# A change to a kernel

A Trainium2 kernel in raw Bass. Each change is traced through the code before it is run; then its result is given, and at the end why.

## The inputs

From the reference program:

~~~python
kernel_name = 'mk_prb_d1_jaxref_r8_c2b5ee'
~~~

The reference program's inputs, by name, type and shape:

~~~text
L0_attn_x: float32 [16, 256, 128]
L0_attn_Wq: float32 [128, 128]
L0_attn_bq: float32 [128]
L0_attn_Wk: float32 [128, 128]
L0_attn_bk: float32 [128]
L0_attn_Wv: float32 [128, 128]
L0_attn_bv: float32 [128]
L0_attn_Wq2: float32 [128, 128]
L0_attn_bq2: float32 [128]
L0_attn_Wk2: float32 [128, 128]
L0_attn_bk2: float32 [128]
L0_attn_Wv2: float32 [128, 128]
L0_attn_bv2: float32 [128]
L0_attn_Wo: float32 [128, 128]
L0_attn_bo: float32 [128]
L0_attn_gamma: float32 [128]
L0_attn_beta: float32 [128]
L0_ffn_wg: float32 [64, 128]
L0_ffn_shared_w1: float32 [768, 128]
L0_ffn_shared_w2: float32 [128, 384]
L0_ffn_expert_w1: float32 [64, 768, 128]
L0_ffn_expert_w2: float32 [64, 128, 384]
~~~

## The kernel

This version passes the check below. Parts that the changes do not touch are left out, as marked.

~~~python
import concourse.bass as bass
from concourse import mybir
from contextlib import ExitStack
def at_least(engine, semaphore, count):
    if count > 0:
        engine.wait_ge(semaphore, count)
def block_kernel(nc, x, weights_d, vectors_d, shared_w, expert_w, const_d, out):
    fp32, fp16, bf16, i32 = mybir.dt.float32, mybir.dt.float16, mybir.dt.bfloat16, mybir.dt.int32
    ALU, ACT, AX = mybir.AluOpType, mybir.ActivationFunctionType, mybir.AxisListType
    P = 128
    B, L, D = x.shape
    T = B * L
    NT = T // P
    TB = L // P
    E = expert_w.shape[0]
    M = 4
    NG = E // M
    CAP, TOPK = 160, 8
    REST = CAP - P
    FC = expert_w.shape[2] // P // 3
    ROW = D + E
    H, DH = 16, D // 16
    EPS_LN, EPS_ATT, EPS_QK = 1e-5, 1e-3, 1e-6
    LOW = -3.0e38
    BEHIND = 23
    RB = 4
    NR = NT // RB
    HALF = NT // 2
    ROUTED, LATE = 4, 8
    EARLY = NT - NG - LATE
# ... lines 31 to 61 left out
    QUAD = 4
    ctx = ExitStack()
    with ctx:
        def sb(name, shape, dt=fp32):
            return ctx.enter_context(nc.sbuf_tensor(name, shape, dt))
        def sem(name):
            return ctx.enter_context(nc.semaphore(name))
        def dram(name, shape, dt=fp32):
            return nc.dram_tensor(name, shape, dt, kind="Internal").ap()
# ... lines 71 to 75 left out
        def const(width):
            nonlocal k
            k += width
            return cpack[:, k - width:k]
        ident, upper_f, before_f = const(P), const(P), const(P)
        earlier, head = const(P), const(P)
        slot_f = const(CAP)
        cols = const(8)
        block4 = const(M)
        jrow = const(M + 1)
        assert k == const_d.shape[1]
        upper = sb("upper", [P, P], bf16)
        slot = sb("slot", [P, CAP], fp16)
        ones, half = sb("ones", [P, P]), sb("half", [P, 8])
        zeros, betas = sb("zeros", [P, 1024]), sb("betas", [P, 1024])
        wpack = sb("wpack", [P, weights_d.shape[1]])
        wqT_s, wkT_s, wvT_s = (wpack[:, k * D:(k + 1) * D] for k in range(3))
        w2_s = wpack[:, 3 * D:6 * D].rearrange("p (k d) -> p k d", k=3)
        wo_s, wg_s = wpack[:, 6 * D:7 * D], wpack[:, 7 * D:7 * D + E]
# ... lines 95 to 127 left out
        gath = sb("gath", [P, 2, M + 1, ROW])
# ... lines 129 to 132 left out
        with ExitStack() as routing:
            diag = routing.enter_context(nc.sbuf_tensor("diag", [P, NT * (P + 1)], bf16))
            step = routing.enter_context(nc.sbuf_tensor("step", [P, NT, M, NT], bf16))
# ... lines 136 to 138 left out
        vrep, eq, dup_t = sb("vrep", [P, P]), sb("eq", [P, 2, P]), sb("dup_t", [P, P])
        dup, first_, vr = sb("dup", [P, 1]), sb("first", [P, 1]), sb("vr", [P, 1])
        u1, eu, f = (sb(n, [P, TB, 2 * D]) for n in ("u1", "eu", "f"))
        vT = sb("vT", [P, L])
        S_s, qk = sb("S_s", [P, D]), sb("qk", [P, TB, D])
        qks, rq = sb("qks", [P, TB, H]), sb("rq", [P, TB, H])
        o_s, oT_s = sb("o_s", [P, TB, D]), sb("oT_s", [P, L])
        st2, mv2 = sb("st2", [P, TB, 6]), sb("mv2", [P, NT, 2])
        var2, rstd2 = sb("var2", [P, NT]), sb("rstd2", [P, NT])
        yg, scrap = sb("yg", [P, TB, D]), sb("scrap", [P, 2])
        bank = [ctx.enter_context(nc.psum_tensor(f"bank{i}", [P, 512], fp32)) for i in range(8)]
        Y, X, A, AQ, AV = bank[3:8]
        s_const, s_w, s_vec, s_shw = sem("const_in"), sem("weights_in"), sem("vectors_in"), sem("shared_in")
        s_ident, s_wg = sem("ident_in"), sem("gate_weights_in")
        x_in = [sem(f"x_in{r}") for r in range(NR)]
        acc_set, pad_set, xn_out = [sem(f"acc_set{i}") for i in range(2)], sem("pad_set"), [sem(f"xn_out{r}") for r in range(NR)]
        gw_out = [sem(f"gw_out{h}") for h in range(len(gate_pieces))]
        cum_out = [sem(f"cum_out{r}") for r in range(NR)]
        cumL_in = [sem(f"cumL_in{k}") for k in range(2)]
        w_in = [[sem(f"expert_up{p}_{m}") for m in range(M)] for p in range(2)]
        wd_in = [[sem(f"expert_down{p}_{m}") for m in range(M)] for p in range(2)]
        g_in = [[sem(f"gathered{p}_{m}") for m in range(M + 1)] for p in range(2)]
        s_sc = [sem(f"scattered{m}") for m in range(M + 1)]
        acc_in = [[sem(f"acc_in{k}_{h}") for h in range(M)] for k in range(2)]
        out_sem = sem("out_done")
        half_set, zeros_set, betas_set, ones_set, cast_done, step_set, diag_set = (sem(n) for n in
            ("half_set", "zeros_set", "betas_set", "ones_set", "cast_done", "step_set", "diag_zeroed"))
        brep_done, fold_done = sem("brep_done"), sem("fold_done")
        stat_d, aggr_d, var_ready, rstd_ready, nb_ready, xn_ready, xb_ready = (sem(n) for n in
            ("stat_d", "aggregated", "var_ready", "rstd_ready", "nb_ready", "xn_ready", "xb_ready"))
        top_ready, left_ready, mask_ready = sem("top_ready"), sem("left_ready"), sem("mask_ready")
        topm_ready, lgm_ready, etop_ready, ex_ready, tsum_ready, wt_ready, gw_ready = (sem(n) for n in
            ("topm_ready", "logits_less_max", "exp_top_ready", "exp_ready", "tsum_ready", "wt_ready", "gw_ready"))
        diag_ready, bounds_done, within_full, cum0_done, qk0_full, qk0_done = (sem(n) for n in
            ("diag_ready", "bounds_done", "first_within_full", "cum0_done", "first_qk_full", "first_qk_done"))
        jb_done, hot_step, table_step, cnt_step, idx_ready = (sem(n) for n in
# ... lines 175 to 177 left out
        x_full, x_done, a_full, a_done, q_full, q_done, v_full, v_done, y_full, y_done = (sem(n) for n in
            ("x_full", "x_done", "a_full", "a_done", "q_full", "q_done", "v_full", "v_done", "y_full", "y_done"))
        h2_full, h1_full, si_done, ac_done = sem("h2_full"), sem("h1_full"), sem("silu_done"), sem("act_done")
        xr_done, wr_step, wrest_done = sem("rest_rows_copied"), sem("wrest_step"), sem("wrest_done")
        vrep_ready, dup_step, idxr_ready = sem("vrep_ready"), sem("dup_step"), sem("idx_rest_ready")
        eu_ready, f_ready, qk_ready, qks_step, rq_ready = (sem(n) for n in
            ("eu_ready", "f_ready", "qk_product", "qks_step", "rq_ready"))
        y_stat, y_aggr, var2_ready, rstd2_ready, yg_ready, res_done = (sem(n) for n in
            ("y_stat", "y_aggr", "var2_ready", "rstd2_ready", "yg_ready", "res_done"))
        sum_done, fin_done = sem("sum_done"), sem("fin_done")
        block = ctx.enter_context(nc.Block())
        xr = x.rearrange("b (j p) d -> p (b j) d", p=P)
        xng_x = xng[0:T, 0:D].rearrange("(p n) d -> p n d", n=NT)
        xng_g = xng[0:T, D:ROW].rearrange("(p n) d -> p n d", n=NT)
        acc_n = [a[0:T, :].rearrange("(p n) d -> p n d", n=NT) for a in acc]
        out_n = out[0:T, :].rearrange("(n p) d -> p n d", p=P)
        def tiles(r):
            return slice(RB * r, RB * r + RB)
        def h_view(n, which, width):
            return bank[(2 * n + 2 - which) % 3][:, 0:FC * width].rearrange("p (c n) -> p c n", c=FC)
        N_ACC = -(-((T + P) * D // P) // 1024)
        NA = NT // M
        def acc_back(k, r):
            h = RB * r // NA
            return ew[k][h][:, 0:NA * D].rearrange("p (n d) -> p n d", d=D)[:, RB * r - NA * h:RB * r - NA * h + RB, :]
        @block.sync
        def _(sp):
            def x_block(r):
                sp.dma_start(x_sb[:, tiles(r), :], xr[:, tiles(r), :]).then_inc(x_in[r], 16)
            def up_weights(g, m):
                sp.dma_start(ew[g % 2][m][:, 0:6 * P], expert_w[M * g + m, :, 0:6 * P]).then_inc(w_in[g % 2][m], 16)
            def down_weights(g, m):
                sp.dma_start(ew[g % 2][m][:, 6 * P:], expert_w[M * g + m, :, 6 * P:]).then_inc(wd_in[g % 2][m], 16)
# ... lines 211 to 227 left out
            def fill(i, k):
                flat = acc[i].rearrange("(p r) d -> p (r d)", p=P)
                n = min(1024, flat.shape[1] - k)
                sp.dma_start(flat[:, k:k + n], (betas, zeros)[i][:, 0:n]).then_inc(acc_set[i], 16)
            def counts_l(k, first, end):
                for m in range(M):
                    src = cum_d.rearrange("(q m) j t -> m j q t", m=M)[m, first:end, :, :]
                    sp.dma_start(cumL[32 * m + first:32 * m + end, :, :], src).then_inc(cumL_in[k], 16)
            def cum_store(r):
                sp.wait_ge(a_done, a_at['counts', r] + 1)
                sp.dma_start(cum_d[:, tiles(r), :], cum[:, r % 4, :, :]).then_inc(cum_out[r], 16)
            def gates_store(h):
                sp.wait_ge(gw_ready, h + 1)
                n = slice(*gate_pieces[h])
                sp.dma_start(xng_g[:, n, :], lg[:, n, :]).then_inc(gw_out[h], 16)
            for r in range(NR):
                sp.wait_ge(xn_ready, RB * (r + 1))
                sp.dma_start(xng_x[:, tiles(r), :], xn[:, tiles(r), :]).then_inc(xn_out[r], 16)
                if r == 2:
                    sp.wait_ge(zeros_set, 1)
                    sp.dma_start(xng[T:T + P, :], zeros[:, 0:ROW]).then_inc(pad_set, 16)
                if 2 <= r < 7:
# ... lines 250 to 262 left out
            counts_l(1, NT - 2 * RB, NT)
            sp.wait_ge(betas_set, 1)
            for k in range(0, 1024 * N_ACC, 1024):
                sp.wait_ge(h1_full, up_at['e', 0, min(k // 1024, 2)] + 1)
                fill(0, k)
            for g in range(NG - 1):
# ... lines 269 to 272 left out
                if g > 0:
                    sp.wait_ge(a_full, a_at['rest', g - 1] + 1)
                down_weights(g + 1, 0)
                sp.wait_ge(h1_full, up_at['e', g, 2] + 1)
# ... lines 277 to 285 left out
            def acc_landed(k):
                sp.wait_ge(a_full, a_at['rest', NG - 2 + k] + 1)
                for g, m in [u for u in scatters if adds_to[u] == k][-M - 1:]:
                    sp.wait_ge(s_sc[m], 16 * (g + 1))
            def acc_load(k, h):
                n = slice(NA * h, NA * h + NA)
                sp.dma_start(ew[k][h][:, 0:NA * D].rearrange("p (n d) -> p n d", d=D), acc_n[k][:, n, :]).then_inc(acc_in[k][h], 16)
# ... lines 293 to 307 left out
        def _(pool):
            pool.memset(half[:, :], -0.5).then_inc(half_set, 1)
            pool.memset(step[:, :, :, :], 1.0).then_inc(step_set, 1)
            pool.memset(mask[:, 0, :], 0.0).then_inc(step_set, 1)
            def row_rstd(r):
                pool.wait_ge(var_ready, 2 * r + 2)
                if r == 0:
                    pool.wait_ge(half_set, 1)
                pool.tensor_tensor(rstd[:, tiles(r)], var[:, tiles(r)], half[:, 0:RB], ALU.pow).then_inc(rstd_ready, 1)
                pool.wait_ge(rstd_ready, r + 1)
                pool.tensor_tensor(nb[:, tiles(r)], negm[:, tiles(r)], rstd[:, tiles(r)], ALU.mult).then_inc(nb_ready, 1)
            def offset(r):
                pool.wait_ge(xn_out[r], 16)
                pool.wait_ge(x_full, x_at['rows', r] + 1)
                pool.tensor_tensor(xn[:, tiles(r), :], xn[:, tiles(r), :], bo_b.unsqueeze(1).to_broadcast([P, RB, D]), ALU.add).then_inc(xb_ready, 1)
            def clear(k):
                n = NT * (P + 1) // 3
                pool.memset(diag[:, n * k:n * k + n], 0.0).then_inc(diag_set, 1)
            def gates(h):
                n = slice(*gate_pieces[h])
                w = n.stop - n.start
                pool.wait_ge(ex_ready, exps_before[h])
                pool.wait_ge(wt_ready, h + 1)
                pool.tensor_tensor(lg[:, n, :], lg[:, n, :], wt[:, n].unsqueeze(2).to_broadcast([P, w, E]), ALU.mult).then_inc(gw_ready, 1)
            def less_max(k):
                n = slice(*exp_pieces[k])
                w = n.stop - n.start
                pool.wait_ge(left_ready, n.stop)
                pool.tensor_tensor(lg[:, n, :], lg[:, n, :], top[:, n, 0:1].to_broadcast([P, w, E]), ALU.subtract).then_inc(lgm_ready, 1)
            row_rstd(0)
            row_rstd(1)
            row_rstd(2)
            pool.wait_ge(step_set, 1)
            for i in range(1, NT):
                pool.memset(step[:, i, :, 0:i], 0.0).then_inc(step_set, 1)
            pool.memset(zeros[:, :], 0.0).then_inc(zeros_set, 1)
            clear(0)
            row_rstd(3)
            clear(1)
            pool.wait_ge(s_const, 16)
            pool.tensor_copy(slot[:, :], slot_f).then_inc(cast_done, 1)
            row_rstd(4)
            clear(2)
# ... lines 351 to 376 left out
            def gather(g, m):
                p = g % 2
                if m == M:
                    pool.wait_ge(idx_ready, g + 1)
                elif g > 1:
                    pool.wait_ge(y_done, down_at['e', g - 2, m] + 1)
                pool.indirect_dma_start(out=gath[:, p, m, :], out_offset=None, in_=xng,
                                        in_offset=bass.IndirectOffsetOnAxis(ap=idx_g[:, g % 4, m:m + 1], axis=0)
                                        ).then_inc(g_in[p][m], 16)
            def scatter(g, m):
                n = scatters.index((g, m))
                before_it = [u for u in scatters[:n] if adds_to[u] == adds_to[g, m]][-1:]
                for pg, pm in before_it:
                    pool.wait_ge(s_sc[pm], 16 * (pg + 1))
                if not before_it:
                    pool.wait_ge(acc_set[adds_to[g, m]], 16 * N_ACC)
                if m < M:
                    pool.wait_ge(y_done, down_at['e', g, m] + 1)
                    src, idx = ys[:, m, :], idx_g[:, g % 4, m:m + 1]
                else:
                    pool.wait_ge(idxr_ready, g + 1)
                    pool.wait_ge(a_done, a_at['sum', g] + 1)
                    src, idx = ys[:, M + 1, :], idx_r[:, g % 2:g % 2 + 1]
                pool.indirect_dma_start(out=acc[adds_to[g, m]],
                                        out_offset=bass.IndirectOffsetOnAxis(ap=idx, axis=0),
                                        in_=src, in_offset=None, compute_op=ALU.add).then_inc(s_sc[m], 16)
            def attention_rstd(k):
                n = slice(QUAD * TB * k, QUAD * TB * (k + 1))
                pool.wait_ge(var2_ready, QUAD * (k + 1))
                pool.tensor_tensor(rstd2[:, n], var2[:, n], half[:, 0:QUAD * TB], ALU.pow).then_inc(rstd2_ready, 1)
            for m in (M, 0, 1, 2, 3):
                gather(0, m)
            offset(6)
            offset(7)
            pool.tensor_copy(betas[:, :].rearrange("p (k d) -> p k d", d=D), beta_b.unsqueeze(1).to_broadcast([P, 8, D])).then_inc(betas_set, 1)
            for g in range(NG):
                if g > 0:
                    scatter(g - 1, 2)
                if g + 1 < NG:
                    gather(g + 1, M)
                    gather(g + 1, 0)
                if g > 0:
                    if g % QUAD == QUAD - 1:
                        attention_rstd(g // QUAD)
                    scatter(g - 1, 3)
                if g + 1 < NG:
                    gather(g + 1, 1)
                scatter(g, 0)
                if g + 1 < NG:
                    gather(g + 1, 2)
# ... lines 427 to 438 left out
        @block.scalar
        def _(act):
            def load_silu():
                act.activation(scrap[:, 0:1], half[:, 0:1], ACT.Silu)
            def load_exp():
                act.activation(scrap[:, 1:2], half[:, 0:1], ACT.Exp)
            def normalise(r):
                act.wait_ge(nb_ready, r + 1)
                for t in range(RB * r, RB * r + RB):
                    act.activation(xn[:, t, :], x_sb[:, t, :], ACT.Identity, scale=rstd[:, t:t + 1], bias=nb[:, t:t + 1]).then_inc(xn_ready, 1)
            def rows_copy(r):
                act.wait_ge(x_full, x_at['rows', r] + 1)
                act.activation(xT[:, r * RB * P:(r + 1) * RB * P], X[:, :], ACT.Copy).then_inc(x_done, 1)
            def logits_copy(r):
                act.wait_ge(q_full, q_at['logits', r] + 1)
                act.activation(lg[:, tiles(r), :].rearrange("p j e -> p (j e)"), AQ[:, 0:RB * E], ACT.Copy).then_inc(q_done, 1)
            def cum_copy(r):
                act.wait_ge(a_full, a_at['counts', r] + 1)
                if r > 3:
                    act.wait_ge(cum_out[r - 4], 16)
                act.activation(cum[:, r % 4, :, :].rearrange("e j t -> e (j t)"), A[0:E, :], ACT.Copy).then_inc(a_done, 1)
            def silu(unit):
                n = up_at[unit]
                width = P if unit[0] == 's' else CAP
                act.wait_ge(h2_full, n + 1)
                act.activation(si[:, n % 2, :, 0:width], h_view(n, 2, width), ACT.Silu).then_inc(si_done, 1)
            def exps(k):
                n = slice(*exp_pieces[k])
                act.wait_ge(topm_ready, k + 1)
                act.activation(topm[:, n, :], topm[:, n, :], ACT.Exp).then_inc(etop_ready, 1)
                act.wait_ge(lgm_ready, k + 1)
                act.activation(lg[:, n, :], lg[:, n, :], ACT.Exp).then_inc(ex_ready, 1)
            def narrow_copy(q):
                act.wait_ge(x_full, x_at['table', q] + 1)
                at_least(act, idx_ready, q)
                act.activation(nar[:, :], X[:, 0:P + 2 * (M + 1)], ACT.Copy).then_inc(x_done, 1)
            def first_copy(g):
                p = g % 2
                act.wait_ge(x_full, x_at['first', g] + 1)
                if g > 1:
                    act.wait_ge(h1_full, up_at['e', g - 2, 3] + 1)
                act.activation(xe[:, p, 0:2, 0:P], X[:, P:3 * P].rearrange("p (m r) -> p m r", m=2), ACT.Copy).then_inc(xr_done, 1)
                act.activation(xe[:, p, :, P:CAP], X[:, 0:P].rearrange("p (m r) -> p m r", m=M), ACT.Copy).then_inc(x_done, 1)
            def pair_copy(g):
                act.wait_ge(x_full, x_at['pair', g] + 1)
                act.activation(xe[:, g % 2, 2:4, 0:P], X[:, 0:2 * P].rearrange("p (m r) -> p m r", m=2), ACT.Copy).then_inc(x_done, 1)
            def y_copy(g, m):
                act.wait_ge(y_full, down_at['e', g, m] + 1)
                at_least(act, s_sc[m], 16 * g)
                act.activation(ys[:, m, :], Y[:, 0:P], ACT.Copy,
                               scale=gath[:, g % 2, m, D + M * g + m:D + M * g + m + 1]).then_inc(y_done, 1)
            def rest_copy(g):
                act.wait_ge(wrest_done, g + 1)
                act.wait_ge(a_full, a_at['rest', g] + 1)
                act.activation(ys[:, M, :], A[:, 0:P], ACT.Copy, scale=wrest[:, g % 2:g % 2 + 1]).then_inc(a_done, 1)
            def sum_copy(g):
                act.wait_ge(a_full, a_at['sum', g] + 1)
                at_least(act, s_sc[M], 16 * g)
                act.activation(ys[:, M + 1, :], A[:, 0:P], ACT.Copy).then_inc(a_done, 1)
            def exp_of(a):
                if a == 0:
                    act.wait_ge(qk0_done, 1)
                else:
                    act.wait_ge(q_done, q_at['qk', a] + 1)
                at_least(act, f_ready, a)
                act.activation(eu[:, :, :], u1[:, :, :], ACT.Exp, bias=cols[:, 7:8]).then_inc(eu_ready, 1)
            def values_copy(a):
                act.wait_ge(v_full, v_at['values', a] + 1)
                if a > 0:
                    act.wait_ge(q_full, q_at['out', a - 1] + 1)
                act.activation(vT[:, :], AV[:, 0:L], ACT.Identity, bias=bvc[:, 0:1]).then_inc(v_done, 1)
            def out_copy(a):
                act.wait_ge(v_full, v_at['out T', a] + 1)
                if a > 0:
                    act.wait_ge(q_full, q_at['project', a - 1] + 1)
                act.activation(oT_s[:, :], AV[:, 0:L], ACT.Copy).then_inc(v_done, 1)
            act.wait_ge(half_set, 1)
            load_silu()
            normalise(0)
            rows_copy(0)
            normalise(1)
            for r in range(NR):
                logits_copy(r)
                if r < ROUTED:
                    silu(('s', r))
                if r == ROUTED - 1:
                    load_exp()
                if r == 0:
                    act.wait_ge(s_const, 16)
                    act.activation(upper[:, :], upper_f, ACT.Copy).then_inc(cast_done, 1)
                else:
                    cum_copy(r - 1)
                if r + 1 < NR:
                    rows_copy(r + 1)
                if r + 2 < NR:
                    normalise(r + 2)
                if r == 4:
                    act.wait_ge(y_full, down_at['fold',] + 1)
                    act.activation(wqkv[:, :], Y[:, 0:3 * D], ACT.Copy).then_inc(y_done, 1)
                if r == 4:
                    exps(0)
# ... lines 540 to 546 left out
            act.wait_ge(within_full, 1)
            act.activation(cum0[:, :], bank[1][:, 0:P], ACT.Copy).then_inc(cum0_done, 1)
            cum_copy(NR - 1)
            load_silu()
# ... lines 551 to 555 left out
            silu(('s', 7))
            narrow_copy(1)
            first_copy(0)
            for g in range(NG):
                attend = g + 1 < B
                silu(('e', g, 0))
                if attend:
                    load_exp()
                if g > 0:
                    y_copy(g - 1, 3)
                if attend:
                    exp_of(g + 1)
                    load_silu()
                pair_copy(g)
                silu(('e', g, 1))
                if g > 0:
                    rest_copy(g - 1)
                if attend:
                    values_copy(g + 1)
                y_copy(g, 0)
                silu(('e', g, 2))
                if g > 0:
                    sum_copy(g - 1)
                y_copy(g, 1)
                silu(('s', EARLY + g))
                if g + 2 < NG:
                    narrow_copy(g + 2)
                silu(('e', g, 3))
                if g + 1 < NG:
                    first_copy(g + 1)
                if attend:
                    out_copy(g + 1)
                y_copy(g, 2)
            y_copy(NG - 1, 3)
            rest_copy(NG - 1)
            sum_copy(NG - 1)
            for s in range(NT - LATE, NT):
                silu(('s', s))
            for r in range(1, NR, 2):
                act.wait_ge(fin_done, r + 1)
                act.dma_start(out_n[:, tiles(r), :], x_sb[:, tiles(r), :]).then_inc(out_sem, 16)
        @block.vector
        def _(dve):
            dve.memset(ones[:, :], 1.0).then_inc(ones_set, 1)
            def statistics(r):
                dve.wait_ge(x_in[r], 16)
                for t in range(RB * r, RB * r + RB):
                    dve.bn_stats(st[:, t, :], x_sb[:, t, :]).then_inc(stat_d, 1)
                dve.wait_ge(stat_d, RB * (r + 1))
                for t in range(RB * r, RB * r + RB):
                    dve.bn_aggr(mv[:, t, :], st[:, t, :]).then_inc(aggr_d, 1)
                dve.wait_ge(aggr_d, RB * (r + 1))
                dve.tensor_scalar(var[:, tiles(r)], mv[:, tiles(r), 1], EPS_LN, None, ALU.add).then_inc(var_ready, 1)
                dve.tensor_scalar(negm[:, tiles(r)], mv[:, tiles(r), 0], -1.0, None, ALU.mult).then_inc(var_ready, 1)
            def shared_mul(s):
                n = up_at['s', s]
                dve.wait_ge(si_done, n + 1)
                dve.wait_ge(h1_full, n + 1)
                if s > 1:
                    dve.wait_ge(y_full, down_at['s', s - 2] + 1)
                dve.tensor_tensor(acs[:, s % 2, :, :], si[:, n % 2, :, 0:P], h_view(n, 1, P), ALU.mult).then_inc(ac_done, 1)
            def expert_mul(g, m):
                n = up_at['e', g, m]
                dve.wait_ge(si_done, n + 1)
                dve.wait_ge(h1_full, n + 1)
                if g > 1:
                    dve.wait_ge(a_full, a_at['rest', g - 2] + 1)
                dve.tensor_tensor(ac[:, g % 2, m, :, :], si[:, n % 2, :, :], h_view(n, 1, CAP), ALU.mult).then_inc(ac_done, 1)
            def shared_add(s):
                dve.wait_ge(y_full, down_at['s', s] + 1)
                dve.wait_ge(xn_ready, s + 1)
                if s >= BEHIND:
                    dve.wait_ge(res_done, s + 1)
                dve.tensor_tensor(x_sb[:, s, :], x_sb[:, s, :], Y[:, 0:P], ALU.add).then_inc(y_done, 1)
            def largest(r):
                dve.wait_ge(q_done, q_at['logits', r] + 1)
                for t in range(RB * r, RB * r + RB):
                    dve.max(top[:, t, :], lg[:, t, :]).then_inc(top_ready, 1)
            def chosen(r):
                dve.wait_ge(top_ready, RB * (r + 1))
                for j in range(RB):
                    dve.match_replace(left[:, j, :], top[:, RB * r + j, :], lg[:, RB * r + j, :], LOW).then_inc(left_ready, 1)
                dve.wait_ge(left_ready, RB * (r + 1))
                dve.tensor_scalar(mask[:, RB * r + 1:RB * r + RB + 1, :], left[:, :, :], LOW / 3, None, ALU.is_lt).then_inc(mask_ready, 1)
            def diagonal(first, end):
                dve.wait_ge(mask_ready, end // RB)
                dve.wait_ge(diag_set, 3)
                dve.tensor_copy(diag[:, :].rearrange("p (n k) -> p n k", k=P + 1)[:, first:end, 0:P].rearrange("p n (m j) -> p n m j", m=M)[:, :, :, 0],
                                mask[:, first + 1:end + 1, 0:M]).then_inc(diag_ready, 1)
            def less_max(k):
                n = slice(*exp_pieces[k])
                w = n.stop - n.start
                dve.wait_ge(left_ready, n.stop)
                dve.tensor_tensor(topm[:, n, :], top[:, n, :], top[:, n, 0:1].to_broadcast([P, w, TOPK]), ALU.subtract).then_inc(topm_ready, 1)
                if k == len(exp_pieces) - 1:
                    dve.wait_ge(lgm_ready, k)
                    dve.tensor_tensor(lg[:, n, :], lg[:, n, :], top[:, n, 0:1].to_broadcast([P, w, E]), ALU.subtract).then_inc(lgm_ready, 1)
            def weights_of(h):
                n = slice(*gate_pieces[h])
                dve.wait_ge(etop_ready, exps_before[h])
                dve.tensor_reduce(tsum[:, n], topm[:, n, :], AX.X, ALU.add).then_inc(tsum_ready, 1)
                dve.wait_ge(tsum_ready, h + 1)
                dve.reciprocal(wt[:, n], tsum[:, n]).then_inc(wt_ready, 1)
            def fold_bias():
                dve.wait_ge(y_full, down_at['fold bias',] + 1)
                dve.wait_ge(s_vec, 16)
                dve.scalar_tensor_tensor(bqk1[:, :], Y[:, 0:2 * D], 1.0, vpack[:, 0:2 * D], ALU.add, ALU.add).then_inc(fold_done, 1)
                dve.tensor_tensor(bvc[:, :], Y[:, 2 * D:2 * D + 1], bcol[:, 3:4], ALU.add).then_inc(y_done, 1)
            def own_counts():
                dve.wait_ge(v_full, v_at['first counts',] + 1)
                dve.tensor_tensor(own[:, :, :], AV[:, 0:2 * E].rearrange("p (k m) -> p k m", m=M),
                                  block4[:, :].unsqueeze(1).to_broadcast([P, 2 * NG, M]), ALU.mult).then_inc(v_done, 1)
                dve.wait_ge(v_done, v_at['first counts',] + 1)
                dve.tensor_reduce(bounds[:, :], own[:, :, :], AX.X, ALU.add).then_inc(bounds_done, 1)
            def tile_bases():
                dve.wait_ge(bounds_done, 1)
                dve.tensor_tensor(jb[:, :, 0:M, 1], base.unsqueeze(2).to_broadcast([P, NG, M]),
                                  block4[:, :].unsqueeze(1).to_broadcast([P, NG, M]), ALU.mult).then_inc(jb_done, 1)
                dve.tensor_copy(jb[:, :, M, 1], base).then_inc(jb_done, 1)
            def table_hot(q):
                if q > 0:
                    dve.wait_ge(x_full, x_at['table', q - 1] + 1)
                else:
                    dve.wait_ge(bounds_done, 1)
                    dve.wait_ge(cast_done, 2)
                dve.tensor_scalar(ge[:, :], slot[:, :], base[:, q:q + 1], None, ALU.is_ge).then_inc(hot_step, 1)
                dve.wait_ge(hot_step, 4 * q + 1)
# ... lines 683 to 691 left out
            def narrow_copy(q):
                dve.wait_ge(x_full, x_at['table', q] + 1)
                dve.tensor_copy(nar[:, :], X[:, 0:P + 2 * (M + 1)]).then_inc(x_done, 1)
            def table_compare(q):
                dve.wait_ge(x_done, x_at['table', q] + 1)
                dve.tensor_tensor(thr[:, :], cols[:, 0:M + 1], small[:, :, 1], ALU.subtract).then_inc(table_step, 1)
                dve.tensor_scalar(hit[:, :], small[:, :, 0], 0.0, None, ALU.is_gt).then_inc(table_step, 1)
                dve.wait_ge(a_full, a_at['table', q] + 1)
                dve.wait_ge(table_step, 4 * q + 1)
                dve.tensor_scalar(le[:, M, :], nar[:, 0:P], thr[:, M:M + 1], None, ALU.is_le, ALU.add, accum_out=cnt[:, M:M + 1]).then_inc(cnt_step, 1)
# ... lines 702 to 721 left out
            def rest_gate(g):
                dve.wait_ge(g_in[g % 2][M], 16 * (g // 2) + 16)
                dve.tensor_tensor(wr_t[:, :], gath[:, g % 2, M, D + M * g:D + M * g + M], block4[:, :], ALU.mult).then_inc(wr_step, 1)
                dve.wait_ge(wr_step, g + 1)
                if g > 1:
                    dve.wait_ge(a_done, a_at['rest', g - 2] + 1)
                dve.tensor_reduce(wrest[:, g % 2:g % 2 + 1], wr_t[:, :], AX.X, ALU.add).then_inc(wrest_done, 1)
            def rest_repeat(g):
                if g == 0:
                    dve.wait_ge(ones_set, 1)
                else:
                    dve.wait_ge(a_full, a_at['same', g - 1] + 1)
                dve.wait_ge(v_ready, g + 1)
                dve.tensor_scalar(vrep[:, :], ones[:, :], v_rest[:, g:g + 1], None, ALU.mult).then_inc(vrep_ready, 1)
            def rest_same(g):
                dve.wait_ge(a_full, a_at['same', g] + 1)
                dve.tensor_scalar(eq[:, g % 2, :], A[:, 0:P], v_rest[:, g:g + 1], None, ALU.is_equal).then_inc(a_done, 1)
            def rest_first(g):
                dve.wait_ge(a_done, a_at['same', g] + 1)
                dve.scalar_tensor_tensor(dup_t[:, :], eq[:, g % 2, :], 1.0, earlier[:, :], ALU.mult, ALU.mult, accum_out=dup[:, 0:1]).then_inc(dup_step, 1)
                dve.wait_ge(dup_step, 3 * g + 1)
                dve.tensor_scalar(first_[:, :], dup[:, :], 0.5, None, ALU.is_lt).then_inc(dup_step, 1)
                dve.wait_ge(dup_step, 3 * g + 2)
                dve.scalar_tensor_tensor(vr[:, :], v_rest[:, g:g + 1], cols[:, 5:6], first_[:, :], ALU.subtract, ALU.mult).then_inc(dup_step, 1)
                dve.wait_ge(dup_step, 3 * g + 3)
                if g > 1:
                    dve.wait_ge(s_sc[M], 16 * (g - 1))
                dve.tensor_scalar(idx_r[:, g % 2:g % 2 + 1], vr[:, :], cols[:, 5:6], None, ALU.add).then_inc(idxr_ready, 1)
            def queries_keys(a):
                if a == 0:
                    dve.wait_ge(qk0_full, 1)
                else:
                    dve.wait_ge(q_full, q_at['qk', a] + 1)
                dve.wait_ge(fold_done, 1)
                at_least(dve, eu_ready, a)
                src, done = (bank[2], qk0_done) if a == 0 else (AQ, q_done)
                dve.tensor_tensor(u1[:, :, :], src[:, :].rearrange("p (j n) -> p j n", j=TB),
                                  bqk1[:, :].unsqueeze(1).to_broadcast([P, TB, 2 * D]), ALU.add).then_inc(done, 1)
            def features(a):
                dve.wait_ge(eu_ready, a + 1)
                if a > 0:
                    dve.wait_ge(v_full, v_at['kq', a - 1] + 1)
                dve.scalar_tensor_tensor(f[:, :, :].rearrange("p j n -> p (j n)"), eu[:, :, :].rearrange("p j n -> p (j n)"), 1.0,
                                         u1[:, :, :].rearrange("p j n -> p (j n)"), ALU.min, ALU.max).then_inc(f_ready, 1)
            def qk_product(a):
                dve.wait_ge(f_ready, a + 1)
                dve.tensor_tensor(qk[:, :, :], f[:, :, 0:D], f[:, :, D:2 * D], ALU.mult).then_inc(qk_ready, 1)
            def qk_sum(a):
                dve.wait_ge(qk_ready, a + 1)
                dve.tensor_reduce(qks[:, :, :], qk[:, :, :].rearrange("p j (h d) -> p j h d", h=H), AX.X, ALU.add).then_inc(qks_step, 1)
            def qk_inverse(a):
                dve.wait_ge(qks_step, 2 * a + 1)
                dve.tensor_scalar(qks[:, :, :], qks[:, :, :], EPS_QK, None, ALU.add).then_inc(qks_step, 1)
                dve.wait_ge(qks_step, 2 * a + 2)
                dve.reciprocal(rq[:, :, :], qks[:, :, :]).then_inc(rq_ready, 1)
            def heads(a):
                dve.wait_ge(v_full, v_at['kq', a] + 1)
                if a > 0:
                    dve.wait_ge(q_full, q_at['out', a - 1] + 1)
                dve.tensor_tensor(S_s[:, :], AV[:, 0:P], head[:, :], ALU.mult).then_inc(v_done, 1)
            def attention_scale(a):
                dve.wait_ge(q_full, q_at['out', a] + 1)
                dve.wait_ge(rq_ready, a + 1)
                if a > 0:
                    dve.wait_ge(v_full, v_at['out T', a - 1] + 1)
                dve.tensor_tensor(o_s[:, :, :].rearrange("p j (h d) -> p (j h) d", h=H),
                                  AQ[:, 0:TB * D].rearrange("p (n d) -> p n d", d=DH),
                                  rq[:, :, :].rearrange("p j h -> p (j h)").unsqueeze(2).to_broadcast([P, TB * H, DH]),
                                  ALU.mult).then_inc(q_done, 1)
            def attention_y(a):
                n = slice(TB * a, TB * a + TB)
                dve.wait_ge(q_full, q_at['project', a] + 1)
                dve.wait_ge(xb_ready, (TB * a + TB - 1) // RB + 1)
                dve.tensor_tensor(xn[:, n, :], AQ[:, 0:TB * D].rearrange("p (j n) -> p j n", j=TB), xn[:, n, :], ALU.add).then_inc(q_done, 1)
            def attention_stats(a):
                n = slice(TB * a, TB * a + TB)
                dve.wait_ge(q_done, q_at['project', a] + 1)
                for j in range(TB):
                    dve.bn_stats(st2[:, j, :], xn[:, TB * a + j, :]).then_inc(y_stat, 1)
                dve.wait_ge(y_stat, TB * (a + 1))
                for j in range(TB):
                    dve.bn_aggr(mv2[:, TB * a + j, :], st2[:, j, :]).then_inc(y_aggr, 1)
                dve.wait_ge(y_aggr, TB * (a + 1))
                dve.tensor_scalar(var2[:, n], mv2[:, n, 1], EPS_ATT, None, ALU.add).then_inc(var2_ready, 1)
            def finish(a):
                dve.wait_ge(rstd2_ready, a // QUAD + 1)
                at_least(dve, res_done, TB * a)
                for j in range(TB):
                    t = TB * a + j
                    dve.scalar_tensor_tensor(yg[:, j, :], xn[:, t, :], mv2[:, t, 0:1], gamma_b, ALU.subtract, ALU.mult).then_inc(yg_ready, 1)
                dve.wait_ge(yg_ready, TB * (a + 1))
                if TB * a < BEHIND:
                    dve.wait_ge(y_done, down_at['s', min(TB * a + TB, BEHIND) - 1] + 1)
                for j in range(TB):
                    t = TB * a + j
                    dve.scalar_tensor_tensor(x_sb[:, t, :], yg[:, j, :], rstd2[:, t:t + 1], x_sb[:, t, :], ALU.mult, ALU.add).then_inc(res_done, 1)
            statistics(0)
            statistics(1)
# ... lines 820 to 915 left out
            def add_back(r):
                dve.wait_ge(acc_in[1][RB * r // NA], 16)
                dve.wait_ge(sum_done, r + 1)
                dve.tensor_tensor(x_sb[:, tiles(r), :], x_sb[:, tiles(r), :], acc_back(1, r), ALU.add).then_inc(fin_done, 1)
# ... lines 920 to 928 left out
                add_back(s - 28)
                shared_add(s)
            for r in range(4, NR):
                add_back(r)
        @block.tensor
        def _(pe):
            def rows_up(r):
                pe.wait_ge(xn_ready, RB * (r + 1))
                at_least(pe, x_done, x_at['rows', r])
                for j in range(RB):
                    last = pe.transpose(X[:, j * P:(j + 1) * P], xn[:, RB * r + j, :], ident)
                last.then_inc(x_full, 1)
            def logits(r):
                pe.wait_ge(x_done, x_at['rows', r] + 1)
                if r == 0:
                    pe.wait_ge(s_wg, 16)
                at_least(pe, q_done, q_at['logits', r])
                for j in range(RB):
                    t = RB * r + j
                    last = pe.matmul(AQ[:, j * E:(j + 1) * E], xT[:, t * P:(t + 1) * P], wg_s[:, :], start=True, stop=True)
                last.then_inc(q_full, 1)
            def counts(r):
                pe.wait_ge(mask_ready, r + 1)
                if r == 0:
                    pe.wait_ge(cast_done, 1)
                at_least(pe, a_done, a_at['counts', r])
                for j in range(RB):
                    last = pe.matmul(A[0:E, j * P:(j + 1) * P], mask[:, RB * r + j + 1, :], upper[:, :], start=True, stop=True)
                last.then_inc(a_full, 1)
            def first_counts(r):
                pe.wait_ge(diag_ready, max(r - ROUTED + 2, 1))
                if r == 0:
                    pe.wait_ge(step_set, NT + 1)
                for n in range(RB * r, RB * r + RB):
                    first, end = n == 0, n == NT - 1
                    counted = pe.matmul(AV[:, 0:2 * E], step[:, n, :, :].rearrange("p m j -> p (m j)"),
                                        mask[:, n:n + 2, :].rearrange("p n e -> p (n e)"), start=first, stop=end)
                    within = pe.matmul(bank[1][:, 0:P], diag[:, P * n:P * n + P], upper[:, :], start=first, stop=end)
                if r == NR - 1:
                    counted.then_inc(v_full, 1)
                    within.then_inc(within_full, 1)
            def fold_weights():
                pe.wait_ge(y_done, down_at['fold',])
                pe.matmul(Y[:, 0:D], wqT_s, w2_s[:, 0, :], start=True, stop=True)
                pe.matmul(Y[:, D:2 * D], wkT_s, w2_s[:, 1, :], start=True, stop=True)
                pe.matmul(Y[:, 2 * D:3 * D], wvT_s, w2_s[:, 2, :], start=True, stop=True).then_inc(y_full, 1)
            def fold_bias():
                pe.wait_ge(brep_done, 2)
                pe.wait_ge(y_done, down_at['fold bias',])
                for k in range(2):
                    pe.matmul(Y[:, k * D:(k + 1) * D], brep[:, k, :], w2_s[:, k, :], start=True, stop=True)
                pe.matmul(Y[:, 2 * D:2 * D + 1], w2_s[:, 2, :], bcol[:, 2:3], start=True, stop=True).then_inc(y_full, 1)
# ... lines 981 to 993 left out
            def shared_down(s):
                pe.wait_ge(ac_done, up_at['s', s] + 1)
                at_least(pe, y_done, down_at['s', s])
                for c in range(FC):
                    last = pe.matmul(Y[:, 0:P], acs[:, s % 2, c, :], shw[:, (2 * FC + c) * P:(2 * FC + c + 1) * P],
                                     start=(c == 0), stop=(c == FC - 1))
                last.then_inc(y_full, 1)
            def table(q):
                pe.wait_ge(a_done, a_at['table', q])
                if q == 0:
                    pe.wait_ge(cum0_done, 1)
                if q == 1:
                    for k in range(2):
                        pe.wait_ge(cumL_in[k], 16 * M)
                within = cum0[:, :] if q == 0 else cumL[:, q, :]
                pe.wait_ge(hot_step, 4 * q + 4)
                for m in range(M):
                    last = pe.matmul(A[:, m * P:(m + 1) * P], ohm[:, m, :], within, start=True, stop=True)
                last.then_inc(a_full, 1)
                if q == 0:
                    pe.wait_ge(jb_done, 3)
                pe.wait_ge(x_done, x_at['table', q])
                pe.matmul(X[:, P:P + 8], oh[:, 0:P], jb[:, q, 0:M, :].rearrange("p m a -> p (m a)"), start=True, stop=True)
                pe.matmul(X[:, 0:P], ohr[:, :, :].rearrange("p m r -> p (m r)"), within, start=True, stop=True)
                pe.matmul(X[:, P + 8:P + 10], ohr[:, :, :].rearrange("p m r -> p (m r)"), jb[:, q, M, :], start=True, stop=True).then_inc(x_full, 1)
            def first_rows(g):
                p = g % 2
                pe.wait_ge(x_done, x_at['first', g])
                for k, m in enumerate((M, 0, 1)):
                    pe.wait_ge(g_in[p][m], 16 * (g // 2) + 16)
                    last = pe.transpose(X[:, k * P:(k + 1) * P], gath[:, p, m, 0:D], ident)
                last.then_inc(x_full, 1)
            def pair_rows(g):
                p = g % 2
                pe.wait_ge(x_done, x_at['pair', g])
                for k, m in enumerate((2, 3)):
                    pe.wait_ge(g_in[p][m], 16 * (g // 2) + 16)
                    last = pe.transpose(X[:, k * P:(k + 1) * P], gath[:, p, m, 0:D], ident)
                last.then_inc(x_full, 1)
            def up(g, m):
                p, n = g % 2, up_at['e', g, m]
                pe.wait_ge(x_done, (x_at['first', g] if m < 2 else x_at['pair', g]) + 1)
                if m < 2:
                    pe.wait_ge(xr_done, g + 1)
                pe.wait_ge(w_in[p][m], 16 * (g // 2) + 16)
                for half_ in (1, 0):
                    if half_ == 1:
                        pe.wait_ge(ac_done, n - 1)
                    else:
                        pe.wait_ge(si_done, n)
                    for c in range(FC):
                        k = half_ * FC + c
                        last = pe.matmul(h_view(n, half_ + 1, CAP)[:, c, :], ew[p][m][:, k * P:(k + 1) * P], xe[:, p, m, :],
                                         start=True, stop=True)
                    last.then_inc(h2_full if half_ else h1_full, 1)
            def down(g, m):
                pe.wait_ge(ac_done, up_at['e', g, m] + 1)
                pe.wait_ge(y_done, down_at['e', g, m])
                pe.wait_ge(wd_in[g % 2][m], 16 * (g // 2) + 16)
                for c in range(FC):
                    last = pe.matmul(Y[:, 0:P], ac[:, g % 2, m, c, 0:P], ew[g % 2][m][:, (6 + c) * P:(7 + c) * P],
                                     start=(c == 0), stop=(c == FC - 1))
                last.then_inc(y_full, 1)
            def down_rest(g):
                pe.wait_ge(a_done, a_at['rest', g])
                for c in range(FC):
                    for m in range(M):
                        last = pe.matmul(A[32 * m:32 * m + 32, 0:P], ac[:, g % 2, m, c, P:CAP], ew[g % 2][m][:, (6 + c) * P:(7 + c) * P],
                                         start=(c == 0), stop=(c == FC - 1))
                last.then_inc(a_full, 1)
            def rest_sum(g):
                pe.wait_ge(a_done, a_at['sum', g])
                pe.matmul(A[:, 0:P], eq[:, g % 2, :], ys[:, M, :], start=True, stop=True).then_inc(a_full, 1)
            def rest_turn(g):
                pe.wait_ge(vrep_ready, g + 1)
                pe.wait_ge(a_done, a_at['same', g])
                pe.transpose(A[:, 0:P], vrep[:, :], ident).then_inc(a_full, 1)
            def queries_keys(a):
                if a == 0:
                    pe.wait_ge(y_done, down_at['fold',] + 1)
                    pe.wait_ge(ac_done, ROUTED)
                else:
                    pe.wait_ge(q_done, q_at['qk', a])
                out_, full = (bank[2], qk0_full) if a == 0 else (AQ, q_full)
                for j in range(TB):
                    t = TB * a + j
                    last = pe.matmul(out_[:, j * 2 * D:(j + 1) * 2 * D], xT[:, t * P:(t + 1) * P], wqkv[:, 0:2 * D], start=True, stop=True)
                last.then_inc(full, 1)
            def values(a):
                pe.wait_ge(v_done, v_at['values', a])
                pe.matmul(AV[:, 0:L], wqkv[:, 2 * D:3 * D], xT[:, a * L:(a + 1) * L], start=True, stop=True).then_inc(v_full, 1)
            def keys_queries(a):
                pe.wait_ge(f_ready, a + 1)
                pe.wait_ge(v_done, v_at['kq', a])
                for j in range(TB):
                    last = pe.matmul(AV[:, 0:P], f[:, j, D:2 * D], f[:, j, 0:D], start=(j == 0), stop=(j == TB - 1))
                last.then_inc(v_full, 1)
            def attention_out(a):
                pe.wait_ge(v_done, v_at['kq', a] + 1)
                pe.wait_ge(q_done, q_at['out', a])
                for j in range(TB):
                    last = pe.matmul(AQ[:, j * D:(j + 1) * D], vT[:, j * P:(j + 1) * P], S_s[:, :], start=True, stop=True)
                last.then_inc(q_full, 1)
            def out_T(a):
                pe.wait_ge(q_done, q_at['out', a] + 1)
                pe.wait_ge(v_done, v_at['out T', a])
                for j in range(TB):
                    last = pe.transpose(AV[:, j * P:(j + 1) * P], o_s[:, j, :], ident)
                last.then_inc(v_full, 1)
            def out_projection(a):
                pe.wait_ge(v_done, v_at['out T', a] + 1)
                pe.wait_ge(q_done, q_at['project', a])
                for j in range(TB):
                    last = pe.matmul(AQ[:, j * D:(j + 1) * D], oT_s[:, j * P:(j + 1) * P], wo_s, start=True, stop=True)
                last.then_inc(q_full, 1)
# ... lines 1109 to 1156 left out
            for g in range(NG):
# ... lines 1158 to 1177 left out
                shared_up(EARLY + g)
                if a < B:
                    attention_out(a)
                if g + 2 < NG:
                    table(g + 2)
                up(g, 3)
                if g + 1 < NG:
                    first_rows(g + 1)
                if a < B:
                    out_T(a)
                down(g, 2)
                if a < B:
                    out_projection(a)
                shared_down(EARLY + g)
            down(NG - 1, 3)
            down_rest(NG - 1)
            shared_up(NT - LATE)
            rest_sum(NG - 1)
# ... lines 1196 to 1199 left out
def kernel(**inputs):
# ... lines 1201 to 1205 left out
    P, M = 128, 4
    x = a['L0_attn_x']
    B, L, D = x.shape
    NT = B * L // P
    def packed(w1, w2):
        up = _np.swapaxes(w1, -1, -2)
        down = _np.swapaxes(w2, -1, -2)
        c = down.shape[-2] // P
        down = down.reshape(down.shape[:-2] + (c, P, D))
        down = _np.swapaxes(down, -3, -2).reshape(down.shape[:-3] + (P, c * D))
        return _np.concatenate([up, down], axis=-1)
    def layer(n):
        return a['L0_attn_' + n]
# ... lines 1219 to 1242 left out
    for n, v in arrays.items():
        v = _np.ascontiguousarray(v)
        given[f"in_{n}"] = v
        args.append(nc.dram_tensor(f"in_{n}", v.shape, _mybir.dt.from_np(v.dtype), kind="ExternalInput").ap())
    args.append(nc.dram_tensor("out_0", (B * L + P, D), _mybir.dt.float32, kind="ExternalOutput").ap())
# ... lines 1248 to 1251 left out
~~~

## The check

Each version is built for the chip and then run in the instruction-level simulator with its race detector on. The run must end, and the outputs must be finite and agree with the reference within bounds. A version can fail by a data race, a semaphore race, a deadlock, NaN or inf, wrong values, a read of memory that it has not written, or a refusal by the build. The simulator fills memory that was never written with NaN and refuses most reads of bytes that still belong to an earlier tile.

## Change 1, to the kernel above

~~~diff
--- before.py
+++ after.py
@@ -85,6 +85,7 @@
         jrow = const(M + 1)
         assert k == const_d.shape[1]
         upper = sb("upper", [P, P], bf16)
+        ident_h = sb("ident_h", [P, P], bf16)
         slot = sb("slot", [P, CAP], fp16)
         ones, half = sb("ones", [P, P]), sb("half", [P, 8])
         zeros, betas = sb("zeros", [P, 1024]), sb("betas", [P, 1024])
@@ -161,8 +162,8 @@
         s_sc = [sem(f"scattered{m}") for m in range(M + 1)]
         acc_in = [[sem(f"acc_in{k}_{h}") for h in range(M)] for k in range(2)]
         out_sem = sem("out_done")
-        half_set, zeros_set, betas_set, ones_set, cast_done, step_set, diag_set = (sem(n) for n in
-            ("half_set", "zeros_set", "betas_set", "ones_set", "cast_done", "step_set", "diag_zeroed"))
+        half_set, zeros_set, betas_set, ones_set, cast_done, step_set, diag_set, ident_cast = (sem(n) for n in
+            ("half_set", "zeros_set", "betas_set", "ones_set", "cast_done", "step_set", "diag_zeroed", "ident_cast"))
         brep_done, fold_done = sem("brep_done"), sem("fold_done")
         stat_d, aggr_d, var_ready, rstd_ready, nb_ready, xn_ready, xb_ready = (sem(n) for n in
             ("stat_d", "aggregated", "var_ready", "rstd_ready", "nb_ready", "xn_ready", "xb_ready"))
@@ -526,6 +527,7 @@
                 if r == 0:
                     act.wait_ge(s_const, 16)
                     act.activation(upper[:, :], upper_f, ACT.Copy).then_inc(cast_done, 1)
+                    act.activation(ident_h[:, :], ident, ACT.Copy).then_inc(ident_cast, 1)
                 else:
                     cum_copy(r - 1)
                 if r + 1 < NR:
@@ -581,11 +583,11 @@
                 if g + 2 < NG:
                     narrow_copy(g + 2)
                 silu(('e', g, 3))
-                if g + 1 < NG:
-                    first_copy(g + 1)
                 if attend:
                     out_copy(g + 1)
                 y_copy(g, 2)
+                if g + 1 < NG:
+                    first_copy(g + 1)
             y_copy(NG - 1, 3)
             rest_copy(NG - 1)
             sum_copy(NG - 1)
@@ -932,6 +934,12 @@
                 add_back(r)
         @block.tensor
         def _(pe):
+            def halves(words):
+                return words.bitcast(bf16).rearrange("p (n h) -> p n h", h=2)
+            def turned(out_, src):
+                for h in range(2):
+                    last = pe.transpose(out_.bitcast(bf16)[:, h * P:h * P + P], halves(src)[:, :, h], ident_h[:, :])
+                return last
             def rows_up(r):
                 pe.wait_ge(xn_ready, RB * (r + 1))
                 at_least(pe, x_done, x_at['rows', r])
@@ -1021,14 +1029,14 @@
                 pe.wait_ge(x_done, x_at['first', g])
                 for k, m in enumerate((M, 0, 1)):
                     pe.wait_ge(g_in[p][m], 16 * (g // 2) + 16)
-                    last = pe.transpose(X[:, k * P:(k + 1) * P], gath[:, p, m, 0:D], ident)
+                    last = turned(X[:, k * P:(k + 1) * P], gath[:, p, m, 0:D])
                 last.then_inc(x_full, 1)
             def pair_rows(g):
                 p = g % 2
                 pe.wait_ge(x_done, x_at['pair', g])
                 for k, m in enumerate((2, 3)):
                     pe.wait_ge(g_in[p][m], 16 * (g // 2) + 16)
-                    last = pe.transpose(X[:, k * P:(k + 1) * P], gath[:, p, m, 0:D], ident)
+                    last = turned(X[:, k * P:(k + 1) * P], gath[:, p, m, 0:D])
                 last.then_inc(x_full, 1)
             def up(g, m):
                 p, n = g % 2, up_at['e', g, m]
@@ -1067,7 +1075,7 @@
             def rest_turn(g):
                 pe.wait_ge(vrep_ready, g + 1)
                 pe.wait_ge(a_done, a_at['same', g])
-                pe.transpose(A[:, 0:P], vrep[:, :], ident).then_inc(a_full, 1)
+                turned(A[:, 0:P], vrep[:, :]).then_inc(a_full, 1)
             def queries_keys(a):
                 if a == 0:
                     pe.wait_ge(y_done, down_at['fold',] + 1)
@@ -1095,10 +1103,12 @@
                     last = pe.matmul(AQ[:, j * D:(j + 1) * D], vT[:, j * P:(j + 1) * P], S_s[:, :], start=True, stop=True)
                 last.then_inc(q_full, 1)
             def out_T(a):
+                if a == 0:
+                    pe.wait_ge(ident_cast, 1)
                 pe.wait_ge(q_done, q_at['out', a] + 1)
                 pe.wait_ge(v_done, v_at['out T', a])
                 for j in range(TB):
-                    last = pe.transpose(AV[:, j * P:(j + 1) * P], o_s[:, j, :], ident)
+                    last = turned(AV[:, j * P:(j + 1) * P], o_s[:, j, :])
                 last.then_inc(v_full, 1)
             def out_projection(a):
                 pe.wait_ge(v_done, v_at['out T', a] + 1)
@@ -1181,11 +1191,11 @@
                 if g + 2 < NG:
                     table(g + 2)
                 up(g, 3)
-                if g + 1 < NG:
-                    first_rows(g + 1)
                 if a < B:
                     out_T(a)
                 down(g, 2)
+                if g + 1 < NG:
+                    first_rows(g + 1)
                 if a < B:
                     out_projection(a)
                 shared_down(EARLY + g)
~~~

### Trace

1. The diff, hunk by hunk.
 - It adds SBUF tensor `ident_h`, [128,128] bf16, 256 bytes per partition.
 - It adds semaphore `ident_cast`.
 - ACT at `r == 0` copies `ident` to `ident_h` and increments `ident_cast`.
 - ACT loop: `first_copy(g + 1)` moves behind `out_copy(g + 1)` and `y_copy(g, 2)`.
 - PE gains `halves` and `turned`, which are bf16 transposes of the two 16-bit halves of fp32 words.
 - `first_rows` and `pair_rows` write bank X through `turned`; `rest_turn` writes bank A; `out_T` writes bank AV and waits for `ident_cast` at `a == 0`.
 - PE loop: `first_rows(g + 1)` moves behind `out_T(a)` and `down(g, 2)`.

2. `ident_h` and `ident_cast`. The names tuple has eight targets and eight strings, so it unpacks. The growth is 256 bytes per partition, and the total cannot be formed from the printed lines. The identity holds only 0 and 1, which bf16 represents exactly. ACT reads `ident` after `rows_copy(0)`, whose wait on `x_full` follows PE's wait for `s_ident`. The copy is one activation, so the semaphore ends at 1, and `pe.wait_ge(ident_cast, 1)` can be met.

3. Can `first_rows(0)` or `rest_turn(0)` read `ident_h` before it is written, since the only explicit wait stands in `out_T(0)`? `first_rows` waits `x_done` at `x_at['first', 0]`. That count includes the row copies of rounds 1 to 7, which ACT issues after the cast (`if r + 1 < NR: rows_copy(r + 1)` follows it in the loop). The Trainium skill describes the ScalarE queue as strict FIFO, so a later copy's increment comes behind the cast in that queue. The position of `out_T(0)` in the prologue is left out; `rest_turn(0)` may lie there too, and its waits `vrep_ready` and `a_done` depend on count copies issued after the cast. Nothing printed shows an early read.

4. Operand legality of `turned`. `src` is an fp32 row of 128 words. `halves(src)` is [128,128,2] bf16, and `[:, :, h]` is [128,128] with step 2. SBUF start addresses are word start plus 0 or 2 bytes, both multiples of the 2-byte element. The identity is bf16 too. The output is bf16 in PSUM; on trn2 TensorE may write the input dtype uncast for transposes. No refusal follows from this.

5. Output placement. `out_` is [128,128] fp32, 512 bytes per partition, and its bitcast is [128,256] bf16.
 - h = 0 writes slots 0 to 127, bytes 0 to 255.
 - h = 1 writes slots 128 to 255, bytes 256 to 511.
 Each is unit step, of even length, starting on a 4-byte boundary, so each element lands at its own address. The pairwise writing of 2-byte transposes, which spoils stepped outputs, does not disturb these runs. The transpose never accumulates, so clearing the bank's bits does not alter the first half's data.

6. Do the readers expect that placement? The source word for row r, column d is (low, high), little end first. After `turned`, output partition d holds all low halves L[0..127], then all high halves H[0..127]. An fp32 reader sees word k for k < 64 as low part L[2k], high part L[2k+1]. For k from 64 to 127 it sees low part H[2(k−64)], high part H[2(k−64)+1]. A correct transpose needs word k = (L[k], H[k]).
 - Trip r = 0: word 0 should be L[0], H[0] but is L[0], L[1].
 - Middle r = 64: it is H[0], H[1], close to the value of row 1.
 - Last r = 127: it is H[126], H[127], close to row 127.

7. Is there a rearrangement in the readers? `first_copy` reads `X[:, P:3 * P].rearrange("p (m r) -> p m r", m=2)` and `X[:, 0:P]` as fp32 with `ACT.Copy`. `pair_copy` reads `X[:, 0:2 * P]` in the same way. `rest_same` reads `A[:, 0:P]` and compares it with `v_rest`. `out_copy` reads `AV[:, 0:L]` with Copy. No hunk touches any of these, none bitcasts to bf16, and no slot interleave exists. The layout mismatch stands.

8. What values result? The gathered rows are `xn`, results of `ACT.Identity` with `scale=rstd` and `bias=nb` in fp32. Their low 16 bits are mantissa tails, effectively arbitrary. For k < 64 the sign and exponent of the word come from L[2k+1], the exponent from bits 14 to 7 of an arbitrary tail. All eight are ones about once in 256. One gathered tile of `first_rows(0)` has 128 × 64 = 8192 such words, so about 32 are NaN or inf, and there are many huge ones up to 1e38 besides. If the transpose were evaluated as arithmetic on bf16, NaN patterns in L would only add more.

9. Where do they go? `first_copy(0)` writes them into `xe[:, 0, 0:2, 0:P]`, with the M tile in `xe[:, 0, :, P:CAP]`. `up(0, 0)` multiplies `xe[:, p, m, :]` over all 128 partitions, so one NaN in a column makes that column of h1 and h2 NaN; large values overflow to inf. `silu` and `expert_mul` carry it into `ac`, `down` into Y, `y_copy` into `ys`, and `scatter` adds it into `acc`. `add_back` puts `acc` into `x_sb`, which is stored to `out`. Gate scales do not remove NaN.

10. The `rest_turn` path. `vrep` repeats `v_rest`. If those are whole numbers held in fp32, their low halves are mostly zero, so words 0 to 63 become 0 and 64 to 127 are pairs of high halves. `eq` is then wrong but finite. `idx_r` is either the value or the padding row by `vr` times 0 or 1 plus `cols[:, 5:6]`, so the address stays in range. Duplicate handling goes wrong, but nothing faults out of bounds.

11. Attention. `o_s` is fp32 with arbitrary tails, and `out_T` scrambles `AV` likewise. `out_copy` puts NaN into `oT_s`, and `out_projection` spreads it over `AQ` into `xn`, then through statistics into `finish`. This is a second, independent NaN route; batch 0's place is in left-out lines.

12. The reorder: can it deadlock? On PE the order is `up(g,3)`, `out_T`, `down(g,2)`, `first_rows(g+1)`, `out_projection`. On ACT it is `silu(e,g,3)`, `out_copy`, `y_copy(g,2)`, `first_copy(g+1)`. Both sides match. At g = 0, `down(0,2)` needs `ac_done` of unit (e,0,2), whose silu is earlier. `y_copy(0,2)` needs only `down(0,2)`. `first_rows(1)` needs `g_in[1]` for M, 0 and 1, which pool issues without waiting on `first_copy`. X still sees table, first, pair in that order, so the `x_at` counts hold. At g = 7 there is no `first_rows`, and B may have ended attention; both are guarded alike. Y and AV orders are unchanged. The reorder closes on matching queues. The DVE sequence is left out.

13. Weighing. The reorder and the `ident_h` ordering give no fault in the printed lines. The halves stored side by side instead of interleaved are certain on every schedule, from `first_rows(0)` on. The outcome could be described as wrong values, but arbitrary mantissa tails used as exponents yield NaN and inf in the first gathered tile, and matmuls spread them. The forecast is a failure with NaN or inf.

Verdict before the run: it produces NaN or inf (chance of passing: 3 in 100).

### Result

The version produced NaN or inf.

~~~text
NonfiniteError: bank7 has 63 nan elements, 0.1922607421875%
~~~

## Trying a fix

Steps 6, 7 and 11 found it. `bank7` is `AV`; 63 of 32768 is 0.1922607421875%, and 32768 is 128 by `L` = 256 words, as `out_copy` reads. The readers must interleave the halves, because a stepped transpose output cannot; `X` and `A` need the same.

~~~diff
--- before.py
+++ after.py
@@ -166,4 +166,6 @@
             ("half_set", "zeros_set", "betas_set", "ones_set", "cast_done", "step_set", "diag_zeroed", "ident_cast"))
         brep_done, fold_done = sem("brep_done"), sem("fold_done")
+        eq_words = sem("eq_words")
+        u16 = mybir.dt.uint16
         stat_d, aggr_d, var_ready, rstd_ready, nb_ready, xn_ready, xb_ready = (sem(n) for n in
             ("stat_d", "aggregated", "var_ready", "rstd_ready", "nb_ready", "xn_ready", "xb_ready"))
@@ -479,9 +481,12 @@
                 if g > 1:
                     act.wait_ge(h1_full, up_at['e', g - 2, 3] + 1)
-                act.activation(xe[:, p, 0:2, 0:P], X[:, P:3 * P].rearrange("p (m r) -> p m r", m=2), ACT.Copy).then_inc(xr_done, 1)
-                act.activation(xe[:, p, :, P:CAP], X[:, 0:P].rearrange("p (m r) -> p m r", m=M), ACT.Copy).then_inc(x_done, 1)
+                act.activation(xe[:, p, 0:2, 0:P].bitcast(u16).rearrange("p m (r h) -> p m r h", h=2),
+                               X[:, P:3 * P].bitcast(u16).rearrange("p (m h r) -> p m r h", m=2, h=2), ACT.Copy).then_inc(xr_done, 1)
+                act.activation(xe[:, p, :, P:CAP].bitcast(u16).rearrange("p m (r h) -> p m r h", h=2),
+                               X[:, 0:P].bitcast(u16).rearrange("p (h m r) -> p m r h", h=2, m=M), ACT.Copy).then_inc(x_done, 1)
             def pair_copy(g):
                 act.wait_ge(x_full, x_at['pair', g] + 1)
-                act.activation(xe[:, g % 2, 2:4, 0:P], X[:, 0:2 * P].rearrange("p (m r) -> p m r", m=2), ACT.Copy).then_inc(x_done, 1)
+                act.activation(xe[:, g % 2, 2:4, 0:P].bitcast(u16).rearrange("p m (r h) -> p m r h", h=2),
+                               X[:, 0:2 * P].bitcast(u16).rearrange("p (m h r) -> p m r h", m=2, h=2), ACT.Copy).then_inc(x_done, 1)
             def y_copy(g, m):
                 act.wait_ge(y_full, down_at['e', g, m] + 1)
@@ -513,5 +518,6 @@
                 if a > 0:
                     act.wait_ge(q_full, q_at['project', a - 1] + 1)
-                act.activation(oT_s[:, :], AV[:, 0:L], ACT.Copy).then_inc(v_done, 1)
+                act.activation(oT_s[:, :].bitcast(u16).rearrange("p (j r h) -> p j r h", j=TB, h=2),
+                               AV[:, 0:L].bitcast(u16).rearrange("p (j h r) -> p j r h", j=TB, h=2), ACT.Copy).then_inc(v_done, 1)
             act.wait_ge(half_set, 1)
             load_silu()
@@ -738,5 +744,8 @@
             def rest_same(g):
                 dve.wait_ge(a_full, a_at['same', g] + 1)
-                dve.tensor_scalar(eq[:, g % 2, :], A[:, 0:P], v_rest[:, g:g + 1], None, ALU.is_equal).then_inc(a_done, 1)
+                dve.tensor_copy(eq[:, g % 2, :].bitcast(u16).rearrange("p (r h) -> p r h", h=2),
+                                A[:, 0:P].bitcast(u16).rearrange("p (h r) -> p r h", h=2)).then_inc(eq_words, 1)
+                dve.wait_ge(eq_words, g + 1)
+                dve.tensor_scalar(eq[:, g % 2, :], eq[:, g % 2, :], v_rest[:, g:g + 1], None, ALU.is_equal).then_inc(a_done, 1)
             def rest_first(g):
                 dve.wait_ge(a_done, a_at['same', g] + 1)
~~~

Each `uint16` value is exact in fp32, so the copies restore both halves of every word in `xe`, `oT_s` and `eq` without bf16 NaN patterns. All old counts stay; `eq_words` orders the staging copy before the in-place comparison. The risks are a refusal of `uint16` by an activation, a `bitcast` of the three-dimensional `xe` slice, and an unprinted dtype of `xe`. The PSUM patterns keep three free dimensions. A pass is more likely than not. Chance of passing: 70 in 100.

The patched version passed the check.

The pass confirms that interleaving the halves at the readers cures the fault, and shows that the build takes the `uint16` views; the patched version was not run on a chip. The bf16 transposes and both moves stay. It gives up direct use of `A` in `rest_same`, which now needs a staging copy and a wait. No run tested the hunks for `X`, `A` and `AV` separately. The PSUM pattern of `rest_same` has two free dimensions, and the others have three. No other printed reader of `turned` is left to mend.

## Why change 1 failed

The rule is address arithmetic from the code: an fp32 reader needs low half L[k] and high half H[k] next to each other, in that order. Before the change, `pe.transpose(..., ident)` moved whole fp32 words, so the plain `ACT.Copy` readers and the comparison in `rest_same` were right. The Trainium skill adds that unit-step runs of even length from a 4-byte boundary land at their own addresses. A chip would therefore not interleave the halves either (not run).

The trace in hindsight. The trace's forecast was right. Steps 5 to 8 decided it, and step 8's rate of one in 256 fits the count reported.

The failure that was reported is not in the gathered tile that step 13 points to. The bank named is `AV`, whereas `first_rows` writes `X`, `bank[4]`. Step 11's attention route was the one met.

Step 12 says "At g = 7 there is no `first_rows`". The printed indices imply NT = 32 (`add_back(s - 28)`), B = 16 and NG = 16, so g = 7 issues `first_rows(8)` and only g = 15 omits it. Its conclusion that the reorder does not deadlock is borne out: the patched version keeps both moves and ran to the end.

Step 10 says that the low halves of `v_rest` are "mostly zero", and that is false. `idx_r` takes `v_rest` as a row number of `acc`, which has T + P = 4224 rows. The high half of an fp32 word holds only seven mantissa bits, so odd numbers above 256, and from 2048 to 4095 all but multiples of 16, have a low half that is not zero. Such a low half uses at most its top five bits, so it cannot supply an exponent of all ones, and the step's "wrong but finite" stands.

Steps 3, 11 and 12 leaned on left-out lines, and step 10 on a guess about `v_rest`. The patched version still transposes through `ident_h` in all four places, so its pass also agrees with step 3, which found no early read.

To carry over. When an fp32 transpose is split into two 16-bit transposes, write out which two halves form word k in the destination and compare with how each fp32 reader takes them. Halves stored as two consecutive blocks are not whole words until a reader interleaves them bit for bit.
